# A change to a kernel

A Trainium2 kernel in Tile for eight cores. Each change is traced through the code before it is run; then its result is given, and at the end why.

## The inputs

From the reference program:

~~~python
kernel_name = 'mk_cond_seq_d2_seqx_r2_e56039'
~~~

The reference program's inputs, by name, type and shape, before any split over the cores:

~~~text
x: bfloat16 [8, 1024, 512]
cond_1024: bfloat16 [8, 512]
L0_cond_Wqkv: bfloat16 [512, 1536]
L0_cond_bqkv: bfloat16 [1536]
L0_cond_Wproj: bfloat16 [512, 512]
L0_cond_bproj: bfloat16 [512]
L0_cond_W1: bfloat16 [512, 2048]
L0_cond_b1: bfloat16 [2048]
L0_cond_W2: bfloat16 [2048, 512]
L0_cond_b2: bfloat16 [512]
L0_cond_Wt: bfloat16 [512, 3072]
L0_cond_bt: bfloat16 [3072]
L0_cond_g1: bfloat16 [512]
L0_cond_be1: bfloat16 [512]
L0_cond_g2: bfloat16 [512]
L0_cond_be2: bfloat16 [512]
L1_cond_w_proj: bfloat16 [1024, 512]
L1_cond_b_proj: bfloat16 [1024]
L1_cond_rms_weight: bfloat16 [512]
~~~

## The kernel

This version passes the check below. Parts that the changes do not touch are left out, as marked.

~~~python
from collections import deque
import concourse.bass as bass
from concourse import mybir
from concourse.masks import make_identity
BF = mybir.dt.bfloat16
F32 = mybir.dt.float32
ALU = mybir.AluOpType
ACT = mybir.ActivationFunctionType
AX = mybir.AxisListType
# ... lines 10 to 16 stand in the diff
        "cond_1024": (("core_a", "core_b", "hbm"), None),
    }
def kernel(tc, ins, outs):
# ... lines 20 to 22 left out
    l1 = lambda n: ins["L1_cond_" + n]
    x_d = ins["x"][0]
    c_d = ins["cond_1024"]
    PE, SC = mybir.EngineType.PE, mybir.EngineType.Activation
    from contextlib import ExitStack
# ... lines 28 to 34 stand in the diff
        U = es.enter_context(tc.sbuf_pool(name="union", bufs=1))
        KB = 1024
        O_WT, O_WQKV, O_HT, O_XB, O_XN, O_WPJ, O_WL = 0, 24 * KB, 36 * KB, 44 * KB, 52 * KB, 56 * KB, 60 * KB
        O_WQ = 68 * KB
        ps_s = es.enter_context(tc.psum_pool(name="ps_s", bufs=3))
        ps_o = es.enter_context(tc.psum_pool(name="ps_o", bufs=1))
# ... lines 41 to 51 stand in the diff
        xb = U.tile([128, 8, 512], BF, name="xb", offset=O_XB)
        x_t = x_d.rearrange("(t p) f -> p t f", p=128)
        wt = U.tile([128, 4, 3072], BF, name="wt", offset=O_WT)
        wt_t = g("Wt").rearrange("(k p) n -> p k n", p=128)
# ... lines 56 to 77 stand in the diff
        nc.sync.dma_start(out=wpj[:], in_=g("Wproj").rearrange("(k p) n -> p k n", p=128))
        bcs = P.tile([128, 5, 512], BF, name="bcs")
        for i, ap in enumerate(
# ... lines 81 to 92 stand in the diff
        nc.vector.tensor_copy(idf[:], idb[:])
        mhalf = P.tile([128, 8], F32, name="mhalf")
        nc.vector.memset(mhalf[:], -0.5)
        onesf = P.tile([128, 128], F32, name="onesf")
        nc.vector.memset(onesf[:], 1.0)
# ... lines 98 to 109 stand in the diff
            th = sm.tile([128, 4], F32, name="th")
            nc.scalar.activation(th[:], col("c", 0, 4), ACT.Tanh, scale=0.5)
            sc1 = sm.tile([128, 4], F32, name="sc1")
            nc.vector.tensor_scalar(sc1[:], th[:], 0.5, 0.5, op0=ALU.mult, op1=ALU.add)
            sc = P.tile([128, 4], BF, name="sc")
            nc.vector.tensor_tensor(sc[:], sc1[:], col("c", 0, 4), op=ALU.mult)
            scb = P.tile([128, 4, 128], BF, name="scb")
            nc.gpsimd.tensor_copy(scb[:], sc[:].unsqueeze(2).to_broadcast([128, 4, 128]))
            def tp_cols(ps, js):
                for n, j in enumerate(js):
                    for k in range(4):
                        nc.tensor.matmul(
                            ps[:, n : n + 1],
                            wt[:, k, j * 128 : (j + 1) * 128],
                            sc[:, k : k + 1],
                            start=(k == 0),
# ... lines 126 to 136 stand in the diff
                nc.vector.tensor_tensor(b[:], s1[:], col(bn, 0, 4), op=ALU.mult)
                nc.vector.tensor_tensor(b[:], b[:], sh[:], op=ALU.add)
                return a, b
            tp1 = stile()[:, 0, :]
            tp_cols(tp1, range(0, 8))
            def ln_stats(srcs, nm):
                n = len(srcs)
                mv = sm.tile([128, 4, 2], F32, name="mv" + nm, tag="mv")
                for i, s in enumerate(srcs):
                    st = sm.tile([128, 6], F32, name="st", tag="st")
                    nc.vector.bn_stats(st[:], s)
                    nc.vector.bn_aggr(mv[:, i, :], st[:])
                ve = sm.tile([128, 4], F32, name="ve" + nm, tag="ve")
                nc.vector.tensor_scalar(ve[:, 0:n], mv[:, 0:n, 1], 1e-5, None, op0=ALU.add)
                rs = sm.tile([128, 4], F32, name="rs" + nm, tag="rs")
                nc.gpsimd.tensor_tensor(rs[:, 0:n], ve[:, 0:n], mhalf[:, 0:n], op=ALU.pow)
                return mv, rs
            hT = U.tile([128, 4, 1024], BF, name="hT", offset=O_HT)
            qT = [P.tile([128, 1024], BF, name=f"qT{j}") for j in range(4)]
            kT = [P.tile([128, 1024], BF, name=f"kT{j}") for j in range(4)]
            xns = {}
            def ln1_norm(G, pr):
                if pr == 0:
                    xns[G] = U.tile([128, 4, 512], BF, name=f"xn{G}", offset=O_XN)
                xn = xns[G]
                ts = [4 * G + 2 * pr, 4 * G + 2 * pr + 1]
                mv, rs = ln_stats([xb[:, t, :] for t in ts], f"g{G}{pr}")
                for i, t in enumerate(ts):
                    nc.vector.tensor_scalar(
# ... lines 166 to 171 stand in the diff
                    s = stile()
                    for kk in range(2):
                        k = kp * 2 + kk
                        pb = s[:, kk, :].bitcast(BF)
                        for i in range(4):
                            nc.tensor.transpose(
                                pb[:, i * 128 : (i + 1) * 128],
                                xn[:, i, k * 128 : (k + 1) * 128], idb[:],
                            )
                        dst = hT[:, k, G * 512 : (G + 1) * 512]
                        if kk == 0:
                            nc.vector.tensor_scalar(
                                dst, pb[:, 0:512], a1[:, k : k + 1], b1m[:, k : k + 1],
                                op0=ALU.mult, op1=ALU.add,
                            )
                        else:
                            nc.scalar.activation(
                                dst, pb[:, 0:512], ACT.Identity,
                                bias=b1m[:, k : k + 1], scale=a1[:, k : k + 1],
# ... lines 191 to 208 stand in the diff
                        start=(k == 0), stop=(k == 3),
                    )
                nc.vector.tensor_copy(
                    vaug[:, t, :, 0:32], ps.rearrange("p (h d) -> p h d", d=32)
                )
            ln1_norm(0, 0)
            ln1_norm(0, 1)
            a1, b1m = mod_coef(tp1, 0, "g1", "be1", "m1")
# ... lines 217 to 231 stand in the diff
            gb = P.tile([128, 2, 512], BF, name="gb")
            gate1, gate2 = (gb[:, i, :] for i in range(2))
            r1 = P.tile([128, 2, 512], BF, name="r1")
            wps = P.tile([128, 4, 512], BF, name="wps")
            b1c = P.tile([128, 16], F32, name="b1c")
            w2s = w2
            a2b = {}
            def f_rows2():
                ps = dps()
                pb = ps[:].bitcast(BF)
                nc.tensor.transpose(pb[:, 0:36], rows2[0:36, :], idb[0:36, 0:36])
                nc.vector.tensor_copy(cols2[:], pb[:, 0:36])
            def f_mod2():
                ps = dps()
                tp_cols(ps, range(12, 20))
                a2, b2 = mod_coef(ps, 12, "g2", "be2", "m2")
                b2b = P.tile([128, 4], BF, name="b2b")
                nc.vector.tensor_copy(b2b[:], b2[:])
                a2b["a2"], a2b["b2b"] = a2, b2b
            def f_w1bias():
                ps = dps()
                for f in range(16):
                    for k in range(4):
                        nc.tensor.matmul(
                            ps[:, f : f + 1], w1[:, k, f * 128 : (f + 1) * 128],
                            a2b["b2b"][:, k : k + 1], start=(k == 0), stop=(k == 3),
                        )
                nc.vector.tensor_tensor(b1c[:], ps[:, 0:16], col("b1", 0, 16), op=ALU.add)
                for k in range(4):
                    nc.vector.tensor_scalar(
                        w1[:, k, :], w1[:, k, :], a2b["a2"][:, k : k + 1], None, op0=ALU.mult
                    )
            def f_gate(dst, c0, bi):
                def f():
                    ps = dps()
                    for k in range(4):
                        nc.tensor.matmul(
                            ps[:], scb[:, k, :], wt[:, k, c0 : c0 + 512],
                            start=(k == 0), stop=(k == 3),
                        )
                    nc.vector.tensor_tensor(dst, ps[:], bcs[:, bi, :], op=ALU.add)
# ... lines 273 to 279 stand in the diff
                for k in range(4):
                    nc.tensor.matmul(
                        ps[:], bvb[:, k, :], wpj[:, k, :], start=(k == 0), stop=(k == 3)
# ... lines 283 to 293 stand in the diff
            def f_xr(t):
                nc.gpsimd.tensor_tensor(xr[:, t, :], xb[:, t, :], r1[:, 0, :], op=ALU.add)
            def f_w2s(k0):
                for k in range(k0, k0 + 4):
                    nc.gpsimd.tensor_tensor(w2s[:, k, :], w2[:, k, :], gate2, op=ALU.mult)
            def f_l1_a():
                cb = bcs[:, 4, :]
                am = sm.tile([128, 1], F32, name="am")
                nc.vector.tensor_reduce(
                    am[:], cb, axis=AX.X, op=ALU.max, apply_absolute_value=True
                )
                nc.vector.tensor_scalar(am[:], am[:], EPS_Q, None, op0=ALU.max)
                ivs = P.tile([128, 1], F32, name="ivs")
                nc.vector.tensor_scalar(ivs[:], am[:], 1.0 / 127.0, None, op0=ALU.mult)
# ... lines 308 to 321 stand in the diff
                    apply_absolute_value=True,
                )
            def f_l1_b():
                rs1 = sm.tile([128, 1], F32, name="rs1")
                nc.vector.tensor_reduce(rs1[:], a2b["rsum"][:], axis=AX.X, op=ALU.add)
                ps = dps()
                nc.tensor.matmul(ps[:, 0:1], onesf[:], rs1[:], start=True, stop=True)
                mean = P.tile([128, 1], F32, name="mean")
# ... lines 330 to 356 stand in the diff
                nc.vector.tensor_tensor(wc[:], wc[:], col("rmsw", 0, 4), op=ALU.mult)
                a2b["wc"] = wc
# ... lines 359 to 365 stand in the diff
                        ps[:, k * 128 : (k + 1) * 128], cbt[:, k, :], idf[:],
# ... lines 367 to 412 stand in the diff
                on = on_tiles[ci]
                t0 = q0 // 128
                st = {}
                x1 = U.tile([128, 2, 512], F32, name=f"x1_{ci}", offset=O_HT)
                x1b = U.tile([128, 2, 512], F32, name=f"x1b_{ci}", offset=O_XB + (ci % 2) * 6 * KB)
                onT = U.tile([128, 4, 256], BF, name=f"onT_{ci}", offset=O_WPJ)
                xn2 = w1b.tile([128, 2, 512], BF, name="xn2", tag="xn2")
                h2T = w1b.tile([128, 4, 256], BF, name="h2T", tag="h2T")
                h1 = U.tile([128, 16, 256], BF, name=f"h1_{ci}", offset=O_WQKV)
                gT = h1
                def f_ot():
                    ps = dps()
                    pb = ps[:].bitcast(BF)
                    for k in range(4):
                        for qs in range(nq):
                            nc.tensor.transpose(
                                pb[:, k * Q + qs * 128 : k * Q + (qs + 1) * 128],
                                on[:, qs, k * 128 : (k + 1) * 128], idb[:],
                            )
                    nc.vector.tensor_copy(
                        onT[:, :, 0:Q], pb[:, 0 : 4 * Q].rearrange("p (k q) -> p k q", k=4)
                    )
                def f_proj(qs):
                    ps = dps()
                    for k in range(4):
                        nc.tensor.matmul(
                            ps[:], onT[:, k, qs * 128 : (qs + 1) * 128], wps[:, k, :],
                            start=(k == 0), stop=(k == 3),
                        )
                    nc.vector.tensor_tensor(x1[:, qs, :], ps[:], xr[:, t0 + qs, :], op=ALU.add)
                    mv, rs = ln_stats([x1[:, qs, :]], f"c{ci}{qs}")
                    nc.gpsimd.tensor_tensor(x1b[:, qs, :], x1[:, qs, :], r1[:, 1, :], op=ALU.add)
                    nc.vector.tensor_scalar(
                        xn2[:, qs, :], x1[:, qs, :], mv[:, 0, 0:1], rs[:, 0:1],
                        op0=ALU.subtract, op1=ALU.mult,
                    )
                def f_h2():
                    ps = dps()
                    pb = ps[:].bitcast(BF)
                    for k in range(4):
                        for i in range(nq):
                            nc.tensor.transpose(
                                pb[:, k * Q + i * 128 : k * Q + (i + 1) * 128],
                                xn2[:, i, k * 128 : (k + 1) * 128], idb[:],
                            )
                    nc.vector.tensor_copy(
                        h2T[:, :, 0:Q], pb[:, 0 : 4 * Q].rearrange("p (k q) -> p k q", k=4)
                    )
                fpu = 512 // Q
                def f_w1(u, ps=None):
                    ps = dps()[:] if ps is None else ps
                    for i in range(fpu):
                        f = u * fpu + i
                        for k in range(4):
                            nc.tensor.matmul(
                                ps[:, i * Q : (i + 1) * Q], w1[:, k, f * 128 : (f + 1) * 128],
                                h2T[:, k, 0:Q], start=(k == 0), stop=(k == 3),
                            )
                    nc.vector.tensor_tensor(
                        h1[:, u * fpu : (u + 1) * fpu, 0:Q],
                        ps.rearrange("p (f q) -> p f q", q=Q),
                        b1c[:, u * fpu : (u + 1) * fpu].unsqueeze(2).to_broadcast([128, fpu, Q]),
# ... lines 475 to 507 stand in the diff
                            jk[:], x2[:], 1.0 / 512.0, x2[:], op0=ALU.mult, op1=ALU.mult,
                            accum_out=ms[:],
                        )
                        nc.vector.tensor_scalar(ms[:], ms[:], 1e-6, None, op0=ALU.add)
                        inv = sm.tile([128, 1], F32, name="inv", tag="inv")
                        nc.gpsimd.tensor_tensor(inv[:], ms[:], mhalf[:, 0:1], op=ALU.pow)
                        y = U.tile([128, 512], F32, name=f"y_{tk}", offset=O_WL + 4 * KB + (tk % 2) * 2 * KB)
                        nc.vector.scalar_tensor_tensor(
                            y[:], x2[:], inv[:], wrow, op0=ALU.mult, op1=ALU.mult
                        )
                        yo = U.tile([128, 512], BF, name=f"yo_{tk}", offset=O_WQ + (tk % 2) * KB)
                        nc.vector.tensor_tensor(yo[:], y[:], srow, op=ALU.add)
                        every = U.tile([128, 8, 512], BF, name=f"every_{tk}", offset=O_WT + (tk % 3) * 8 * KB)
                        with tc.collective(
                            replica_groups=[list(range(8))], shared_outs=[every[:]], sems=1
# ... lines 523 to 526 left out
                            )
                            cc.wait_inc(recv, inc, acquire=[every[:]])
# ... lines 529 to 550 stand in the diff
            def emit_qk(p):
                ci, j, kb, kpb = periods[p]
                q0, Q = CHUNKS[ci]
                res = []
                for pr in range(2):
                    s = stile()
                    for hh in range(2):
                        h = pr * 2 + hh
                        for i in range(kpb):
                            kt = kb * kpb + i
                            nc.tensor.matmul(
                                s[:, hh, i * Q : (i + 1) * Q],
                                kT[j][32 * h : 32 * h + 32, kt * 128 : (kt + 1) * 128],
                                qT[j][32 * h : 32 * h + 32, q0 : q0 + Q],
                                start=True, stop=True,
                            )
                    res.append(s)
                return res
            def emit_exp(p, ss):
                ci, j, kb, kpb = periods[p]
                q0, Q = CHUNKS[ci]
                W = Q * kpb
                res = []
                for s in ss:
                    pt = pt_pool.tile([128, 2, 512], BF, name="pt", tag="pt")
# ... lines 576 to 583 stand in the diff
                    o_ps["t"] = ps_o.tile([128, 2, 4, 33], F32, name="o", tag="o")
                o = o_ps["t"]
                for i in range(kpb):
                    kt = kb * kpb + i
                    for qs in range(nq):
                        for h in range(4):
                            nc.tensor.matmul(
                                o[:, qs, h, :],
                                pts[h // 2][:, h % 2, i * Q + qs * 128 : i * Q + (qs + 1) * 128],
                                vaug[:, kt, 4 * j + h, :],
                                start=(kt == 0 and qs == 0 and h == 0), stop=(kt == 7),
                                skip_group_check=True,
                            )
                if kb == 8 // kpb - 1:
                    if j == 0:
                        on_tiles[ci] = P.tile([128, CHUNKS[ci][1] // 128, 512], BF, name=f"on_{ci}")
                    on = on_tiles[ci]
                    rec = sm.tile([128, 2, 4], F32, name="rec", tag="rec")
                    nc.vector.reciprocal(rec[:, 0:nq, :], o[:, 0:nq, :, 32])
                    nc.vector.tensor_tensor(
                        on[:, 0:nq, j * 128 : (j + 1) * 128].rearrange("p q (h d) -> p q h d", d=32),
                        o[:, 0:nq, :, 0:32],
                        rec[:, 0:nq, :].unsqueeze(3).to_broadcast([128, nq, 4, 32]),
                        op=ALU.mult,
                    )
                    if j == 3:
# ... lines 610 to 627 stand in the diff
~~~

## The check

Each version is built for the chip and then run in the instruction-level simulator with its race detector on. The run must end, and the outputs must be finite and agree with the reference within bounds. A version can fail by a data race, a semaphore race, a deadlock, NaN or inf, wrong values, a read of memory that it has not written, or a refusal by the build. The simulator fills memory that was never written with NaN and refuses most reads of bytes that still belong to an earlier tile. Tile gives a tile its slot at its first write; tiles of one tag take their slots in the order in which the code first writes them, while other ready work may be reordered; a deadlock over slots is found when the kernel is built. The race detector takes semaphore waits and drains, with what follows from them, as order. Queue order serves between TensorE's matmuls and transposes, except in the row-tile case below; on another engine it does not order a compute instruction's write after an earlier compute instruction's read, whatever the distance. It also counts as data races, when nothing orders them, two engines on one PSUM bank and 32-partition quadrant, reads included; two matmuls from different row tiles of one tiling mode into one bank and quadrant; and two Pool instructions in which different Q7 cores both read or both write the same 16 partitions, the cores being counted from each operand's start partition. A wait on an engine's compute instruction covers its earlier compute instructions. Most reads of SBUF or PSUM bytes last written under another tensor's name are refused, padding included.

## Change 1, to the kernel above

~~~diff
--- before.py
+++ after.py
@@ -10,7 +10,6 @@
 CHUNKS = [(0, 256), (256, 256), (512, 256), (768, 128), (896, 128)]
 MAGIC = 12582912.0
 EPS_Q = 1e-5
-FILL_NS = 930.0
 def input_shard_spec():
     return {
         "x": (("core_a", "core_b", "hbm"), None, None),
@@ -28,7 +27,7 @@
     es = ExitStack()
     with es:
         P = es.enter_context(tc.sbuf_pool(name="const", bufs=1))
-        pt_pool = es.enter_context(tc.sbuf_pool(name="pt", bufs=6))
+        pt_pool = es.enter_context(tc.sbuf_pool(name="pt", bufs=10))
         w2b = es.enter_context(tc.sbuf_pool(name="work2", bufs=2))
         w1b = es.enter_context(tc.sbuf_pool(name="work1", bufs=1))
         sm = es.enter_context(tc.sbuf_pool(name="small", bufs=4))
@@ -41,11 +40,12 @@
         ps_d = es.enter_context(tc.psum_pool(name="ps_d", bufs=1))
         def stile():
             return ps_s.tile([128, 2, 512], F32, name="s", tag="s")
-        rows = P.tile([48, 128], BF, name="rows")
-        rows2 = P.tile([40, 128], BF, name="rows2")
+        rowc = P.tile([4, 128], BF, name="rowc")
+        rows = P.tile([44, 128], BF, name="rows")
+        rows2 = P.tile([36, 128], BF, name="rows2")
         R = {}
-        def ld_rows(tile_, base, name, ap, off, n):
-            nc.sync.dma_start(
+        def ld_rows(eng, tile_, base, name, ap, off, n):
+            eng.dma_start(
                 out=tile_[off : off + n, :], in_=ap.rearrange("(a p) -> a p", p=128)
             )
             R[name] = base + off
@@ -56,22 +56,22 @@
         wqkv = U.tile([128, 4, 1536], BF, name="wqkv", offset=O_WQKV)
         wqkv_t = g("Wqkv").rearrange("(k p) n -> p k n", p=128)
         nc.sync.dma_start(out=xb[:, 0:2, :], in_=x_t[:, 0:2, :])
-        ld_rows(rows, 0, "c", c_d[0], 0, 4)
+        ld_rows(nc.scalar, rowc, 0, "c", c_d[0], 0, 4)
         nc.sync.dma_start(out=xb[:, 2:4, :], in_=x_t[:, 2:4, :])
+        ld_rows(nc.scalar, rows, 4, "bt", g("bt"), 0, 24)
+        ld_rows(nc.scalar, rows, 4, "g1", g("g1"), 24, 4)
+        ld_rows(nc.scalar, rows, 4, "be1", g("be1"), 28, 4)
+        ld_rows(nc.scalar, rows, 4, "bqkv", g("bqkv"), 32, 12)
         nc.sync.dma_start(out=wt[:, :, 0:1024], in_=wt_t[:, :, 0:1024])
-        ld_rows(rows, 0, "bt", g("bt"), 4, 24)
-        ld_rows(rows, 0, "g1", g("g1"), 28, 4)
-        ld_rows(rows, 0, "be1", g("be1"), 32, 4)
-        ld_rows(rows, 0, "bqkv", g("bqkv"), 36, 12)
         nc.sync.dma_start(out=wqkv[:, :, 0:1024], in_=wqkv_t[:, :, 0:1024])
         nc.sync.dma_start(out=xb[:, 4:6, :], in_=x_t[:, 4:6, :])
         nc.sync.dma_start(out=xb[:, 6:8, :], in_=x_t[:, 6:8, :])
         nc.sync.dma_start(out=wqkv[:, :, 1024:1536], in_=wqkv_t[:, :, 1024:1536])
-        ld_rows(rows2, 48, "g2", g("g2"), 0, 4)
-        ld_rows(rows2, 48, "be2", g("be2"), 4, 4)
-        ld_rows(rows2, 48, "b1", g("b1"), 8, 16)
-        ld_rows(rows2, 48, "bp1", l1("b_proj"), 24, 8)
-        ld_rows(rows2, 48, "rmsw", l1("rms_weight"), 32, 4)
+        ld_rows(nc.sync, rows2, 48, "g2", g("g2"), 0, 4)
+        ld_rows(nc.sync, rows2, 48, "be2", g("be2"), 4, 4)
+        ld_rows(nc.sync, rows2, 48, "b1", g("b1"), 8, 16)
+        ld_rows(nc.sync, rows2, 48, "bp1", l1("b_proj"), 24, 8)
+        ld_rows(nc.sync, rows2, 48, "rmsw", l1("rms_weight"), 32, 4)
         nc.sync.dma_start(out=wt[:, :, 1024:2048], in_=wt_t[:, :, 1024:2048])
         nc.sync.dma_start(out=wt[:, :, 2048:3072], in_=wt_t[:, :, 2048:3072])
         wpj = U.tile([128, 4, 512], BF, name="wpj", offset=O_WPJ)
@@ -81,12 +81,12 @@
             [g("bt")[1024:1536], g("bt")[2560:3072], g("bproj"), g("b2"), c_d[0]]
         ):
             nc.sync.dma_start(out=bcs[:, i, :], in_=ap[0:512].partition_broadcast(128))
-        wl = U.tile([128, 8, 512], BF, name="wl", offset=O_WL)
-        nc.sync.dma_start(out=wl[:], in_=l1("w_proj").rearrange("(a p) n -> p a n", p=128))
         w1 = P.tile([128, 4, 2048], BF, name="w1")
         nc.sync.dma_start(out=w1[:], in_=g("W1").rearrange("(k p) n -> p k n", p=128))
         w2 = P.tile([128, 16, 512], BF, name="w2")
         nc.sync.dma_start(out=w2[:], in_=g("W2").rearrange("(k p) n -> p k n", p=128))
+        wl = U.tile([128, 8, 512], BF, name="wl", offset=O_WL)
+        nc.sync.dma_start(out=wl[:], in_=l1("w_proj").rearrange("(a p) n -> p a n", p=128))
         idb = P.tile([128, 128], BF, name="idb")
         make_identity(nc, idb[:])
         idf = P.tile([128, 128], F32, name="idf")
@@ -98,12 +98,20 @@
         vaug = P.tile([128, 8, 16, 33], BF, name="vaug")
         nc.vector.memset(vaug[:, :, :, 32:33], 1.0)
         with tc.manual_schedule(engines={PE, SC}):
+            cols = P.tile([128, 48], F32, name="cols")
+            cols2 = P.tile([128, 36], F32, name="cols2")
+            warm = U.tile([128, 512], BF, name="warm", offset=O_WQ)
+            nc.gpsimd.memset(warm[:], 0.0)
+            wps_ = stile()
+            for _ in range(12):
+                nc.tensor.matmul(wps_[:, 0, :], idb[:], warm[:], start=True, stop=True)
             tps = stile()
             rps = tps[:, 0, :].bitcast(BF)
-            nc.tensor.transpose(rps[:, 0:48], rows[:, :], idb[0:48, 0:48])
-            cols = P.tile([128, 48], F32, name="cols")
-            cols2 = P.tile([128, 36], F32, name="cols2")
+            nc.tensor.transpose(rps[:, 0:4], rowc[:, :], idb[0:4, 0:4])
+            nc.tensor.transpose(rps[:, 4:48], rows[:, :], idb[0:44, 0:44])
             nc.vector.tensor_copy(cols[:], rps[:, 0:48])
+            for _ in range(6):
+                nc.tensor.matmul(wps_[:, 0, :], idb[:], warm[:], start=True, stop=True)
             def col(n, i=0, m=1):
                 r = R[n] + i
                 return cols[:, r : r + m] if r < 48 else cols2[:, r - 48 : r - 48 + m]
@@ -126,11 +134,12 @@
                             stop=(k == 3),
                         )
             def mod_coef(ps, j0, gn, bn, nm):
+                bt1 = sm.tile([128, 4], F32, name="bt1" + nm)
+                nc.vector.tensor_scalar(bt1[:], col("bt", j0 + 4, 4), 1.0, None, op0=ALU.add)
+                s1 = sm.tile([128, 4], F32, name="s1" + nm)
+                nc.vector.tensor_tensor(s1[:], ps[:, 4:8], bt1[:], op=ALU.add)
                 sh = sm.tile([128, 4], F32, name="sh" + nm)
                 nc.vector.tensor_tensor(sh[:], ps[:, 0:4], col("bt", j0, 4), op=ALU.add)
-                s1 = sm.tile([128, 4], F32, name="s1" + nm)
-                nc.vector.tensor_tensor(s1[:], ps[:, 4:8], col("bt", j0 + 4, 4), op=ALU.add)
-                nc.vector.tensor_scalar(s1[:], s1[:], 1.0, None, op0=ALU.add)
                 a = P.tile([128, 4], F32, name="a" + nm)
                 nc.vector.tensor_tensor(a[:], s1[:], col(gn, 0, 4), op=ALU.mult)
                 b = P.tile([128, 4], F32, name="b" + nm)
@@ -166,6 +175,21 @@
                         xn[:, 2 * pr + i, :], xb[:, t, :], mv[:, i, 0:1], rs[:, i : i + 1],
                         op0=ALU.subtract, op1=ALU.mult,
                     )
+            def ln1_tr2(G, kp):
+                xn = xns[G]
+                pb = dps()[:].bitcast(BF)
+                for kk in range(2):
+                    for i in range(4):
+                        nc.tensor.transpose(
+                            pb[:, kk * 512 + i * 128 : kk * 512 + (i + 1) * 128],
+                            xn[:, i, (kp * 2 + kk) * 128 : (kp * 2 + kk + 1) * 128], idb[:],
+                        )
+                for kk in range(2):
+                    k = kp * 2 + kk
+                    nc.vector.tensor_scalar(
+                        hT[:, k, G * 512 : (G + 1) * 512], pb[:, kk * 512 : (kk + 1) * 512],
+                        a1[:, k : k + 1], b1m[:, k : k + 1], op0=ALU.mult, op1=ALU.add,
+                    )
             def ln1_tr(G):
                 xn = xns[G]
                 for kp in range(2):
@@ -191,18 +215,23 @@
                             )
             def dps():
                 return ps_d.tile([128, 512], F32, name="d", tag="d")
-            def qk_proj(dst, ft, G, ps=None):
-                ps = dps() if ps is None else ps
+            def qk_proj(dst, ft, G, ps=None, act=False):
+                ps = dps()[:] if ps is None else ps
                 for k in range(4):
                     nc.tensor.matmul(
                         ps, wqkv[:, k, ft * 128 : (ft + 1) * 128],
                         hT[:, k, G * 512 : (G + 1) * 512], start=(k == 0), stop=(k == 3),
                     )
-                nc.vector.tensor_scalar(
-                    dst[:, G * 512 : (G + 1) * 512], ps, col("bqkv", ft), None, op0=ALU.add
-                )
+                if act:
+                    nc.scalar.activation(
+                        dst[:, G * 512 : (G + 1) * 512], ps, ACT.Identity, bias=col("bqkv", ft)
+                    )
+                else:
+                    nc.vector.tensor_scalar(
+                        dst[:, G * 512 : (G + 1) * 512], ps, col("bqkv", ft), None, op0=ALU.add
+                    )
             def v_proj(t, ps=None):
-                ps = dps() if ps is None else ps
+                ps = dps()[:] if ps is None else ps
                 for k in range(4):
                     nc.tensor.matmul(
                         ps, hT[:, k, t * 128 : (t + 1) * 128], wqkv[:, k, 1024:1536],
@@ -217,15 +246,13 @@
             ln1_tr(0)
             s = stile()
             qk_proj(kT[0], 4, 0, s[:, 0, :])
-            qk_proj(qT[0], 0, 0, s[:, 1, :])
+            qk_proj(qT[0], 0, 0, s[:, 1, :], act=True)
             ln1_norm(1, 0)
             ln1_norm(1, 1)
-            for t in range(0, 4, 2):
+            def v_pair(t):
                 s = stile()
                 v_proj(t, s[:, 0, :])
                 v_proj(t + 1, s[:, 1, :])
-            ln1_tr(1)
-            qk_proj(kT[0], 4, 1)
             xr = P.tile([128, 8, 512], F32, name="xr")
             rw = P.tile([128, 2, 512], F32, name="rw")
             wrow, srow = (rw[:, i, :] for i in range(2))
@@ -273,7 +300,7 @@
                 return f
             bvb = P.tile([128, 4, 128], BF, name="bvb")
             def f_bv():
-                nc.gpsimd.tensor_copy(
+                nc.vector.tensor_copy(
                     bvb[:], col("bqkv", 8, 4).unsqueeze(2).to_broadcast([128, 4, 128])
                 )
                 ps = dps()
@@ -283,11 +310,11 @@
                     )
                 rt = w2b.tile([128, 512], BF, name="rt", tag="wq2")
                 nc.vector.tensor_tensor(rt[:], ps[:], bcs[:, 2, :], op=ALU.add)
-                nc.gpsimd.tensor_tensor(r1[:, 0, :], rt[:], gate1, op=ALU.mult)
+                nc.vector.tensor_tensor(r1[:, 0, :], rt[:], gate1, op=ALU.mult)
                 for t in range(2):
                     f_xr(t)
                 for k in range(4):
-                    nc.gpsimd.tensor_tensor(wps[:, k, :], wpj[:, k, :], gate1, op=ALU.mult)
+                    nc.vector.tensor_tensor(wps[:, k, :], wpj[:, k, :], gate1, op=ALU.mult)
                 nc.gpsimd.tensor_tensor(r1[:, 1, :], bcs[:, 3, :], gate2, op=ALU.mult)
                 for t in range(2, 8):
                     f_xr(t)
@@ -308,14 +335,15 @@
                 scl = P.tile([128, 1], F32, name="scl")
                 nc.vector.reciprocal(scl[:], am[:])
                 nc.vector.tensor_scalar(scl[:], scl[:], 127.0, None, op0=ALU.mult)
-                cq = P.tile([128, 512], F32, name="cq")
-                nc.gpsimd.tensor_scalar(cq[:], cb, scl[:], MAGIC, op0=ALU.mult, op1=ALU.add)
+                cf = w1b.tile([128, 512], F32, name="cf", tag="cbt")
+                nc.vector.tensor_scalar(cf[:], cb, scl[:], MAGIC, op0=ALU.mult, op1=ALU.add)
                 nc.vector.tensor_scalar(
-                    cq[:], cq[:], MAGIC + 127.0, MAGIC - 128.0, op0=ALU.min, op1=ALU.max
+                    cf[:], cf[:], MAGIC + 127.0, MAGIC - 128.0, op0=ALU.min, op1=ALU.max
                 )
-                nc.gpsimd.tensor_scalar(cq[:], cq[:], -MAGIC, ivs[:], op0=ALU.add, op1=ALU.mult)
+                cq = P.tile([128, 512], BF, name="cq")
+                nc.vector.tensor_scalar(cq[:], cf[:], -MAGIC, None, op0=ALU.add)
                 rsum = P.tile([128, 8], F32, name="rsum")
-                a2b["cq"], a2b["rsum"] = cq, rsum
+                a2b["cq"], a2b["rsum"], a2b["ivs"] = cq, rsum, ivs
             def f_l1_s(a):
                 nc.vector.tensor_reduce(
                     a2b["rsum"][:, a : a + 1], wl[:, a, :], axis=AX.X, op=ALU.add,
@@ -330,27 +358,26 @@
                 nc.vector.tensor_scalar(
                     mean[:], ps[:, 0:1], 1.0 / (1024 * 512), EPS_Q, op0=ALU.mult, op1=ALU.max
                 )
-                wsc = P.tile([128, 1], F32, name="wsc")
-                nc.vector.reciprocal(wsc[:], mean[:])
+                hi = P.tile([128, 2], F32, name="hi")
+                nc.vector.tensor_scalar(hi[:, 0:1], mean[:], 0.5, None, op0=ALU.mult)
+                nc.vector.tensor_scalar(hi[:, 1:2], mean[:], -0.5, None, op0=ALU.mult)
+                emb = P.tile([128, 2, 8], F32, name="emb2")
+                a2b["emb2"], a2b["mean"], a2b["hi"] = emb, mean, hi
+            def f_l1_q(a):
+                for i, op in enumerate((ALU.is_gt, ALU.is_lt)):
+                    t3 = w2b.tile([128, 512], BF, name="wq3", tag="wq3")
+                    nc.vector.scalar_tensor_tensor(
+                        t3[:], wl[:, a, :], a2b["hi"][:, i : i + 1], a2b["cq"][:],
+                        op0=op, op1=ALU.mult, accum_out=a2b["emb2"][:, i, a : a + 1],
+                    )
+            def f_l1_c():
                 emb = P.tile([128, 8], F32, name="emb")
-                a2b["emb"], a2b["mean"], a2b["wsc"] = emb, mean, wsc
-            def f_l1_q(a):
-                t1 = U.tile([128, 512], F32, name=f"wq1_{a}", offset=O_WQ + (a % 2) * 2 * KB)
-                nc.gpsimd.tensor_scalar(
-                    t1[:], wl[:, a, :], a2b["wsc"][:], MAGIC, op0=ALU.mult, op1=ALU.add
+                a2b["emb"] = emb
+                e2 = a2b["emb2"]
+                nc.vector.tensor_tensor(emb[:], e2[:, 0, :], e2[:, 1, :], op=ALU.subtract)
+                nc.vector.tensor_scalar(
+                    emb[:], emb[:], a2b["mean"][:], a2b["ivs"][:], op0=ALU.mult, op1=ALU.mult
                 )
-                nc.vector.tensor_scalar(
-                    t1[:], t1[:], MAGIC + 1.0, MAGIC - 1.0, op0=ALU.min, op1=ALU.max
-                )
-                t2 = w2b.tile([128, 512], BF, name="wq2", tag="wq2")
-                nc.gpsimd.tensor_scalar(t2[:], t1[:], -MAGIC, 1.0, op0=ALU.add, op1=ALU.mult)
-                t3 = w2b.tile([128, 512], BF, name="wq3", tag="wq3")
-                nc.vector.scalar_tensor_tensor(
-                    t3[:], t2[:], a2b["mean"][:], a2b["cq"][:], op0=ALU.mult, op1=ALU.mult,
-                    accum_out=a2b["emb"][:, a : a + 1],
-                )
-            def f_l1_c():
-                emb = a2b["emb"]
                 nc.vector.tensor_tensor(emb[:], emb[:], col("bp1", 0, 8), op=ALU.add)
                 wc = P.tile([128, 4], F32, name="wc")
                 nc.vector.tensor_scalar(wc[:], emb[:, 0:4], 1.0, None, op0=ALU.add)
@@ -359,7 +386,7 @@
             def f_l1_d(which):
                 src = a2b["wc"][:, 0:4] if which == 0 else a2b["emb"][:, 4:8]
                 cbt = w1b.tile([128, 4, 128], F32, name="cbt", tag="cbt")
-                nc.gpsimd.tensor_copy(cbt[:], src.unsqueeze(2).to_broadcast([128, 4, 128]))
+                nc.vector.tensor_copy(cbt[:], src.unsqueeze(2).to_broadcast([128, 4, 128]))
                 ps = dps()
                 for k in range(4):
                     nc.tensor.matmul(
@@ -367,46 +394,71 @@
                         start=True, stop=True,
                     )
                 nc.vector.tensor_copy(wrow if which == 0 else srow, ps[:])
-            fill = deque()
-            def add(cost, fn, deadline=10**9, earliest=0):
-                fill.append((cost, fn, deadline, earliest))
-            def run_fill(p, budget):
-                while fill:
-                    cost, fn, dl, ea = fill[0]
-                    must = any(f[2] <= p for f in fill)
-                    if not must and (budget < 0.5 * cost or ea > p):
-                        break
-                    fill.popleft()
-                    budget += fn() or 0.0
-                    budget -= cost
-            D1 = 880.0
-            for t in range(4, 8):
-                add(D1, lambda t=t: v_proj(t), 3)
-            for j in range(1, 4):
-                add(D1, lambda j=j: qk_proj(kT[j], 4 + j, 0), 4 * j - 2)
-                add(D1, lambda j=j: qk_proj(qT[j], j, 0), 4 * j - 2)
-                add(D1, lambda j=j: qk_proj(kT[j], 4 + j, 1), 4 * j)
-            add(100.0, f_rows2)
-            add(800.0, f_mod2)
-            add(D1, f_gate(gate1, 1024, 0))
-            add(D1, f_gate(gate2, 2560, 1))
-            add(D1, f_bv)
+            qkv, cond, mlp = deque(), deque(), deque()
+            last_slot = [0]
+            def need(fn, dl):
+                qkv.append((fn, dl))
+            need(lambda: v_pair(0), 0)
+            need(lambda: qk_proj(kT[1], 5, 0), 1)
+            need(lambda: qk_proj(qT[1], 1, 0), 1)
+            need(lambda: v_pair(2), 1)
+            need(lambda: ln1_tr2(1, 0), 2)
+            need(lambda: ln1_tr2(1, 1), 2)
+            need(lambda: qk_proj(kT[0], 4, 1), 3)
+            need(lambda: v_pair(4), 5)
+            need(lambda: qk_proj(kT[1], 5, 1), 5)
+            need(lambda: v_pair(6), 6)
+            for j in (2, 3):
+                need(lambda j=j: qk_proj(kT[j], 4 + j, 0), 4 * j - 1)
+                need(lambda j=j: qk_proj(qT[j], j, 0), 4 * j - 1)
+                need(lambda j=j: qk_proj(kT[j], 4 + j, 1), 4 * j + 1)
+            cond.append(f_rows2)
+            cond.append(f_mod2)
+            cond.append(f_gate(gate1, 1024, 0))
+            cond.append(f_gate(gate2, 2560, 1))
+            cond.append(f_bv)
+            cond.append(f_w1bias)
             for j in range(4):
-                add(D1, lambda j=j: qk_proj(qT[j], j, 1), 15)
-            late = []
-            late.append((1600.0, f_w1bias))
+                cond.append(lambda j=j: qk_proj(qT[j], j, 1))
+            side = deque()
             for k0 in range(0, 16, 4):
-                late.append((0.0, lambda k0=k0: f_w2s(k0)))
-            late.append((0.0, f_l1_a))
+                side.append(lambda k0=k0: f_w2s(k0))
+            side.append(f_l1_a)
             for a in range(8):
-                late.append((0.0, lambda a=a: f_l1_s(a)))
-            late.append((200.0, f_l1_b))
-            for a in range(8):
-                late.append((0.0, lambda a=a: f_l1_q(a)))
-            late.append((0.0, f_l1_c))
-            late.append((500.0, lambda: f_l1_d(0)))
-            late.append((500.0, lambda: f_l1_d(1)))
-            late = deque(late)
+                side.append(lambda a=a: f_l1_s(a))
+            def l1_tail():
+                f_l1_b()
+                for a in range(8):
+                    side.append(lambda a=a: f_l1_q(a))
+                side.append(f_l1_c)
+            cond.append(l1_tail)
+            cond2 = deque([lambda: f_l1_d(0), lambda: f_l1_d(1)])
+            def run_need(p):
+                while qkv and qkv[0][1] <= p:
+                    qkv.popleft()[0]()
+            def slot(p):
+                if p >= 14 and side:
+                    side.popleft()()
+                if qkv:
+                    qkv.popleft()[0]()
+                    return
+                if cond and (len(cond) > 1 or not side):
+                    cond.popleft()()
+                    return
+                if not cond and not side and cond2:
+                    cond2.popleft()()
+                    return
+                if mlp and mlp[0][0] != "burst" and p >= mlp[0][1] + (
+                    last_slot[0] if mlp[0][2] else 0
+                ):
+                    _, _, _, fn = mlp.popleft()
+                    fn()
+                    last_slot[0] = p
+            def burst_ready(p):
+                return (
+                    mlp and mlp[0][0] == "burst" and p >= last_slot[0] + mlp[0][1]
+                    and not qkv and not cond
+                )
             def mlp_chunk(ci, p0, last):
                 q0, Q = CHUNKS[ci]
                 nq = Q // 128
@@ -475,33 +527,38 @@
                         op=ALU.add,
                     )
                 nu = 16 // fpu
-                def f_burst():
-                    half = nu // 2
+                half = nu // 2
+                def f_gelu(hh):
+                    nc.scalar.activation(
+                        gT[:, hh * 8 : hh * 8 + 8, 0:Q], h1[:, hh * 8 : hh * 8 + 8, 0:Q], ACT.Gelu
+                    )
+                def f_burst(qk_next):
+                    f_gelu(0)
                     s = None
                     for n, u in enumerate(range(half, nu)):
                         if n % 2 == 0:
                             s = stile()
                         f_w1(u, s[:, n % 2, :])
-                    f_gelu()
-                    return 0.0 if last else 5500.0
-                def f_gelu():
-                    for hh in range(2):
-                        nc.scalar.activation(
-                            gT[:, hh * 8 : hh * 8 + 8, 0:Q], h1[:, hh * 8 : hh * 8 + 8, 0:Q], ACT.Gelu
-                        )
-                def f_w2(qs, part):
-                    if part == 0:
-                        st["ps"] = dps()
-                    ps = st["ps"]
+                    f_gelu(1)
+                    r = qk_next()
+                    st["s"] = stile()
+                    f_w2(0)
+                    f_w2(1)
+                    return r
+                def f_w2(part):
+                    for qs in range(nq):
+                        f_w2q(qs, part)
+                def f_w2q(qs, part):
+                    ps = st["s"][:, qs, :]
                     for k in range(part * 4, part * 4 + 4):
                         nc.tensor.matmul(
-                            ps[:], gT[:, k, qs * 128 : (qs + 1) * 128], w2s[:, k, :],
+                            ps, gT[:, k, qs * 128 : (qs + 1) * 128], w2s[:, k, :],
                             start=(k == 0), stop=(k == 15),
                         )
                     if part == 3:
                         tk = t0 + qs
                         x2 = U.tile([128, 512], F32, name=f"x2_{tk}", offset=O_WL + (tk % 2) * 2 * KB)
-                        nc.vector.tensor_tensor(x2[:], ps[:], x1b[:, qs, :], op=ALU.add)
+                        nc.vector.tensor_tensor(x2[:], ps, x1b[:, qs, :], op=ALU.add)
                         jk = w2b.tile([128, 512], BF, name="jk", tag="jk")
                         ms = sm.tile([128, 1], F32, name="ms", tag="ms")
                         nc.vector.scalar_tensor_tensor(
@@ -529,22 +586,23 @@
                         nc.sync.dma_start(
                             out=out[:, tk * 128 : tk * 128 + 128, :].rearrange("r p f -> p r f"), in_=every[:]
                         )
-                add(250.0 * nq, f_ot, earliest=p0 + 1)
+                mlp.append(("d", p0 + 1, False, f_ot))
                 for qs in range(nq):
-                    add(D1, lambda qs=qs: f_proj(qs))
-                add(250.0 * nq, f_h2, earliest=p0 + 4 + nq)
-                for u in range(nu // 2):
-                    add(D1, lambda u=u: f_w1(u))
-                add(D1 * nu / 2, f_burst)
-                for qs in range(nq):
-                    for part in range(4):
-                        add(D1, lambda qs=qs, part=part: f_w2(qs, part))
+                    mlp.append(("d", 1, True, lambda qs=qs: f_proj(qs)))
+                mlp.append(("d", 2, True, f_h2))
+                for u in range(half):
+                    mlp.append(("d", 1, True, lambda u=u: f_w1(u)))
+                mlp.append(("burst", 1, True, f_burst))
+                mlp.append(("w2", 0, True, lambda: f_w2(2)))
+                mlp.append(("w2", 1, True, lambda: f_w2(3)))
             periods = []
             for ci, (q0, Q) in enumerate(CHUNKS):
                 kpb = max(1, 512 // Q)
                 for j in range(4):
                     for kb in range(8 // kpb):
                         periods.append((ci, j, kb, kpb))
+            av_order = list(periods)
+            periods[2:8] = [periods[i] for i in (4, 5, 2, 3, 6, 7)]
             on_tiles = {}
             o_ps = {}
             SCALE = 32.0**-0.5
@@ -576,8 +634,8 @@
                     nc.scalar.activation(pt[:, :, 0:W], s[:, :, 0:W], ACT.Exp, scale=SCALE)
                     res.append(pt)
                 return res
-            def emit_av(p, pts):
-                ci, j, kb, kpb = periods[p]
+            def emit_av(p, key, pts):
+                ci, j, kb, kpb = key
                 q0, Q = CHUNKS[ci]
                 nq = Q // 128
                 if kb == 0:
@@ -610,18 +668,43 @@
                         mlp_chunk(ci, p + 1, ci == len(CHUNKS) - 1)
             NP = len(periods)
             ss = emit_qk(0)
-            prev = None
+            done = {}
+            nav = 0
+            def avs(p, upto, limit):
+                nonlocal nav
+                n = 0
+                while nav < NP and n < limit and av_order[nav] in done and done[av_order[nav]][0] <= upto:
+                    emit_av(p, av_order[nav], done.pop(av_order[nav])[1])
+                    nav += 1
+                    n += 1
             for p in range(NP):
-                run_fill(p, 0.0)
+                if burst_ready(p):
+                    pts = emit_exp(p, ss)
+                    done[periods[p]] = (p, pts)
+                    avs(p, p - 1, 2)
+                    fn = mlp.popleft()[3]
+                    last_slot[0] = p
+                    ss = fn(lambda: emit_qk(p + 1) if p + 1 < NP else None)
+                    continue
+                run_need(p)
                 nss = emit_qk(p + 1) if p + 1 < NP else None
                 pts = emit_exp(p, ss)
-                if prev is not None:
-                    emit_av(p - 1, prev)
-                run_fill(p, FILL_NS)
-                if p >= 14 and late:
-                    for _ in range(2):
-                        if late:
-                            late.popleft()[1]()
-                prev, ss = pts, nss
-            emit_av(NP - 1, prev)
-            run_fill(10**9, 1e18)
+                done[periods[p]] = (p, pts)
+                avs(p, p - 1, 2)
+                slot(p)
+                ss = nss
+            avs(NP, NP, NP)
+            while mlp or cond or cond2 or side:
+                while side:
+                    side.popleft()()
+                while cond:
+                    cond.popleft()()
+                while side:
+                    side.popleft()()
+                while cond2:
+                    cond2.popleft()()
+                kind, _, _, fn = mlp.popleft()
+                if kind == "burst":
+                    fn(lambda: None)
+                else:
+                    fn()
~~~

### Trace

**Step 1. Hunks, in order.**
- `FILL_NS` goes; `pt` goes from 6 to 10 slots.
- `rows` splits into `rowc` [4,128] and `rows` [44,128]; `rows2` becomes [36,128]; `ld_rows` takes an engine, and some loads issue from `nc.scalar`.
- `wl`'s load moves after `w1` and `w2`.
- `warm` (1 KiB at `O_WQ`), `wps_` and 18 dummy matmuls are added; two transposes fill `rps[:, 0:48]`.
- `mod_coef` is reordered with `bt1`.
- `ln1_tr2` uses one `d` bank; `qk_proj` gains an `act` path; `v_pair` becomes a function.
- `f_bv` and the L1 functions move from Pool to Vector; `cf`, bf16 `cq`, `hi` and `emb2` are new.
- The cost-driven `fill`/`late` queues become `qkv`, `cond`, `side`, `cond2` and `mlp`, run by `slot(p)`.
- `f_burst` and `f_w2` use an `s` tile; `periods[2:8]` is permuted; `avs` follows `av_order`.

**Step 2. Row transposes.** `rowc` is written on 4 partitions and `rows` on 24+4+4+12 = 44. `rps[:, 0:4]` and `rps[:, 4:48]` cover the 48 columns copied to `cols`. Both counts are even and both starts (bytes 0 and 8) are 4-byte aligned, so the pairwise 2-byte transpose write that the Trainium skill's PSUM page describes puts each element at its own address. `R["bt"]` = 4+0, g1 28, be1 32, bqkv 36: the same columns as before. `rows2` needs 4+4+16+8+4 = 36, and `f_rows2` reads 36. Closed by these sums.

**Step 3. PSUM banks.** An `s` tile is 4 KiB, two banks; three make 6, plus `o` (264 fp32, one bank) and `d` (one bank): 8. `wps_` is written by TensorE only, and `warm` by its memset before the matmuls. `ln1_tr2` writes 1024 bf16 = 2 KiB, exactly the `d` bank. No fault.

**Step 4. `qkv` queue by hand.** It has 16 entries with deadlines 0,1,1,1,2,2,3,5,5,6,7,7,9,11,11,13.
- p=0: `run_need` takes `v_pair(0)`; `slot` takes kT[1] G0. (2 gone)
- p=1: need takes qT[1] and `v_pair(2)`; slot takes `ln1_tr2(1,0)`. (5)
- p=2: need takes `ln1_tr2(1,1)`; slot takes kT[0] G1. (7)
- p=3: `v_pair(4)`; p=4: kT[1] G1; p=5: `v_pair(6)`; p=6: kT[2] G0. (11)
- p=7: need takes qT[2]; slot takes kT[2] G1. (13)
- p=8, 9, 10: kT[3] G0, qT[3], kT[3] G1. (16, empty)

**Step 5. Does any `emit_qk` or `emit_av` read ahead of its writer?** After the permutation, periods 2 and 3 are (0,1,0) and (0,1,1). `emit_qk(2)` at p=1 needs kT[1] and qT[1] G0, both emitted by then. `emit_qk(4)` at p=3 needs kT[0] G1, emitted at p=2. `emit_qk(6)` at p=5 needs kT[1] G1, emitted at p=4. The AV of (0,0,2), at p=5, reads `vaug` 4 and 5, written by `v_pair(4)` at p=3; (0,0,3), at p=6, reads 6 and 7 from p=5. All are preceded by their writers.

**Step 6. `cond` against `side`.** `cond` starts being popped once `qkv` is empty: p=11 `f_rows2`, p=12 `f_mod2`, p=13 `f_gate(gate1, ...)`, p=14 `f_gate(gate2, ...)`. The question is whether `side` starts before that. `slot` opens with `if p >= 14 and side:` / `side.popleft()()`, ahead of the `cond` branch. The first `side` entry is `f_w2s(0)`, which runs `nc.gpsimd.tensor_tensor(w2s[:, k, :], w2[:, k, :], gate2, op=ALU.mult)` for k=0..3. So at p=14 the code emits four reads of `gate2` and only then the `f_gate(gate2, 2560, 1)` that writes it.

**Step 7. Could another line write `gate2` earlier?** `gate2` is `gb[:, 1, :]`; `gb` comes from the one-buffer pool `P` with its own name and no offset. The only writer printed is `f_gate`'s `nc.vector.tensor_tensor(dst, ps[:], bcs[:, bi, :], ...)`. At p=13 gate1 fills `gb[:, 0, :]`, which gives `gb` its slot but leaves the second half unwritten. No burst can shift the count: `mlp` first receives entries when chunk 0's last AV is emitted, at p=16. Tile builds dependences from the order of the code, so the earlier Pool read gets a WAR edge before the later write rather than a RAW edge after it. The read therefore meets never-written bytes on every schedule. Nothing closes this.

**Step 8. Later `side` work against `mlp`.** The 13 `side` entries go at p=14..26, and `l1_tail` runs at p=26, pushing 9 more. Chunk 0's `f_ot` runs at p=21, the projections at 22 and 23, `f_h2` at 25, four `f_w1` at 27..30, and the burst at 31 (`burst_ready` does not test `side`). Then `f_w2(2)` runs at 32 and `f_w2(3)` at 33. By then `side` has given `f_l1_q(0)` to `f_l1_q(5)` (27..30, 32, 33). So `f_w2(3)` writes `x2` at `O_WL` over `wl` before `f_l1_q(6)` and `f_l1_q(7)` read it. It also reads `wrow` and `srow` before `f_l1_d`, which waits in `cond2` for `side` to be empty. This is a second read of unwritten memory, also certain by the counts.

**Step 9. Remaining places.** x1 over `hT`, h1 over `wqkv` and onT over `wpj` all come after their old readers: the qT G1 projections are at p=17..20 and `f_bv` at p=15. The Vector ops moved from Pool have SBUF inputs starting at partition 0. `scalar_tensor_tensor` with `is_gt` uses a [128,1] fp32 scalar. These raise nothing.

**Step 10. Weighing.** The earliest fault is `f_w2s(0)` at p=14 reading `gb[:, 1, :]` one call ahead of its only writer; `wrow` and `wl` at p=33 follow. The bytes are never-written SBUF, filled with NaN, so the nearest rival is a NaN report in `w2s`. The first event, however, is the unwritten read itself. The forecast is a failure by reading memory not yet written.

Verdict before the run: it reads memory that it has not written, or goes out of bounds (chance of passing: 3 in 100).

### Result

The version read memory that it had not written, or went out of bounds.

~~~text
concourse.bass_interp.WorkerFailure: Worker process crashed during simulation: 1 (exit code 1), 2 (exit code 1), 3 (exit code 1), 4 (exit code 1), 5 (exit code 1), 6 (exit code 1), 7 (exit code 1), 8 (exit code 1)
Worker 1 raised RuntimeError: Attempt to read data for sbuf tensor gb_352 (id: 67) accessed memory that's uninitialized
(The other workers' errors are in this exception's `raised`, and on stderr.)
~~~

## Trying a fix

Steps 6 and 7 found this: the message's `gb_352` is `gb`, whose second half `f_w2s` reads as `gate2` at p=14, ahead of its writer. The line `if p >= 14 and side:` sets it off. Its single pop also causes step 8's clash over `wl`, `wrow` and `srow`, so both need mending.

~~~diff
--- before.py
+++ after.py
@@ -438,6 +438,8 @@
                     qkv.popleft()[0]()
             def slot(p):
-                if p >= 14 and side:
-                    side.popleft()()
+                if p >= 15:
+                    for _ in range(2):
+                        if side:
+                            side.popleft()()
                 if qkv:
                     qkv.popleft()[0]()
~~~

`gate2` is emitted at p=14, `f_w2s` from 15. Two pops a slot empty the 13 entries at 21, where `l1_tail` runs; `f_l1_c` and `f_l1_d(0)` come at 26, `f_l1_d(1)` at 27. The burst is then at 33 and `f_w2(3)` at 35, after all readers of `wl` and both writers of `rw`. No space is added. The risk left is a race in the burst or collective part that the early stop hid. Chance of passing: 76 in 100.

The patched version passed the check.

The pass confirms the later, doubled popping as a whole; the patched version was not run on a chip. It cures the fault: the write of `gate2` is emitted at p=14 and the first read at p=15. It gives up a period's head start and the single-entry pacing. Neither half was tested alone. The order still rests on period numbers: `burst_ready` tests neither `side` nor `cond2`, so a guard there would be sturdier for `wrow` and `srow`; the reads of `gate2` would need one of their own. The try's clash over `wl` was none: Tile holds the first write of an overlapping tile until the last use of the tile written earlier on its bytes, so `x2` and `y` would have waited for `f_l1_q(6)` and `f_l1_q(7)`. Besides `gate2`, only the reads of `wrow` and `srow` ahead of `f_l1_d` needed mending.

## Why change 1 failed

The rule comes from the stated check: a version can fail by a read of bytes that no instruction has written, and this read of `gate2` was refused. Tile takes its dependences from the order of the code, so a write emitted after a read is held behind it and cannot supply it.

Before the change, the `fill` queue protected these lines. By its costs and deadlines it emits gate2 at p=11, while `late` starts at p=14.

A chip would be harmed too: the code scales `w2` in place by whatever those bytes held (not run).

The trace in hindsight. Steps 6 and 7 decided it, and the real cause was reached. Step 8 is wrong in "writes `x2` at `O_WL` over `wl` before `f_l1_q(6)` and `f_l1_q(7)` read it". The two x2 tiles cover `wl` rows 0 to 3, and `y_1`, emitted in the same call, covers rows 6 and 7; but Tile holds the first writes of all these tiles until the last use of `wl`, although that use is emitted later. Step 10's "`wrow` and `wl` at p=33" holds for `wrow` only.

The second fault, the reads of `wrow` and `srow`, was not reached, since the first stopped the simulation. The patched version lacks it by count: `f_l1_d(0)` runs at p=26 and `f_l1_d(1)` at p=27, before `f_w2(3)` at p=35. The first result settles the unwritten read of `gb`; it says nothing of p=33.

To carry over. When emission moves to several queues drained in turn, count the period at which each producer and its consumer are popped, including which queue is served first within one period.
